# SBUF layout reordered: float32r operand buffers grouped together, and the start-up, early and late scratch overlays rearranged around a fixed gap

A Trainium2 kernel in raw Bass, reviewed for correctness before it was run.

## The reference

~~~python
import numpy as np
import jax
import jax.numpy as jnp
def _softmax(x, axis=-1):
    return jax.nn.softmax(x, axis=axis)
def _gelu(x):
    return jax.nn.gelu(x, approximate=True)
def _silu(x):
    return jax.nn.silu(x)
def _sigmoid(x):
    return jax.nn.sigmoid(x)
def _layernorm(x, axis=-1, eps=1e-05):
    m = jnp.mean(x, axis=axis, keepdims=True)
    v = jnp.var(x, axis=axis, keepdims=True)
    return (x - m) / jnp.sqrt(v + eps)
def _scatter_add(tgt, idx, src, axis=0):
    return tgt.at[idx].add(src)
def _segment_sum(src, seg, n):
    return jax.ops.segment_sum(src, seg, n)
kernel_name = 'mk_adaln_d1_jaxref_r2_60d3a0'
def setup_inputs(seed: int=0):
    np.random.seed(seed)
    _w = jnp.asarray
    def _L0_attn_setup():
        import jax, jax.numpy as jnp
        import numpy as np
        EMBED_DIM = 512
        NUM_HEADS = 16
        HEAD_DIM = EMBED_DIM // NUM_HEADS
        def _feature_map(x):
            return jax.nn.elu(x) + 1.0
        def _split_heads(x, bsz, seq_len):
            return x.reshape(bsz, seq_len, NUM_HEADS, HEAD_DIM).transpose(0, 2, 1, 3)
        key = jax.random.key(seed)
        ks = jax.random.split(key, 9)
        s = 0.02
        E = EMBED_DIM
        return {'hidden_states': jax.random.normal(ks[0], (4, 2048, E), dtype=jnp.float32), 'Wq': jax.random.normal(ks[1], (E, E), dtype=jnp.float32) * s, 'bq': jnp.zeros((E,), dtype=jnp.float32), 'Wk': jax.random.normal(ks[2], (E, E), dtype=jnp.float32) * s, 'bk': jnp.zeros((E,), dtype=jnp.float32), 'Wv': jax.random.normal(ks[3], (E, E), dtype=jnp.float32) * s, 'bv': jnp.zeros((E,), dtype=jnp.float32), 'Wo': jax.random.normal(ks[4], (E, E), dtype=jnp.float32) * s, 'bo': jnp.zeros((E,), dtype=jnp.float32)}
    _L0_attn_in = _L0_attn_setup()
    def _L0_ffn_setup():
        import jax, jax.numpy as jnp
        import numpy as np
        B, S, H, DV = (4, 2048, 512, 512)
        E, INNER, P, K = (8, 32, 8, 2)
        def _ln(v, g, b, eps=1e-05):
            m = jnp.mean(v, axis=-1, keepdims=True)
            var = jnp.var(v, axis=-1, keepdims=True)
            return (v - m) * jax.lax.rsqrt(var + eps) * g + b
        key = jax.random.key(seed)
        ks = jax.random.split(key, 8)
        sc = lambda d: 1.0 / np.sqrt(d)
        return {'x': jax.random.normal(ks[0], (B, S, H), jnp.float32), 'Wv': jax.random.normal(ks[1], (DV, H), jnp.float32) * sc(H), 'bv': jnp.zeros((DV,), jnp.float32), 'Wg': jax.random.normal(ks[2], (E, DV), jnp.float32) * sc(DV), 'bg': jnp.zeros((E,), jnp.float32), 'Wp': jax.random.normal(ks[3], (E, P, DV), jnp.float32) * sc(DV), 'alpha': jnp.zeros((), jnp.float32), 'g_r': jnp.ones((E,), jnp.float32), 'b_r': jnp.zeros((E,), jnp.float32), 'g_c': jnp.ones((E,), jnp.float32), 'b_c': jnp.zeros((E,), jnp.float32), 'W1': jax.random.normal(ks[4], (E, INNER, DV), jnp.float32) * sc(DV), 'b1': jnp.zeros((E, INNER), jnp.float32), 'W2': jax.random.normal(ks[5], (E, DV, INNER), jnp.float32) * sc(INNER), 'b2': jnp.zeros((E, DV), jnp.float32)}
    _L0_ffn_in = _L0_ffn_setup()
    _L0_c = _w((lambda *s: np.random.randn(*s).astype(np.float32) * 0.05)(1, 512))
    _L0_wmod = _w((lambda *s: np.random.randn(*s).astype(np.float32) * 0.05)(512, 6 * 512) * 512 ** (-0.5))
    _d = {'L0_attn_hidden_states': _L0_attn_in['hidden_states'], 'L0_attn_Wq': _L0_attn_in['Wq'], 'L0_attn_bq': _L0_attn_in['bq'], 'L0_attn_Wk': _L0_attn_in['Wk'], 'L0_attn_bk': _L0_attn_in['bk'], 'L0_attn_Wv': _L0_attn_in['Wv'], 'L0_attn_bv': _L0_attn_in['bv'], 'L0_attn_Wo': _L0_attn_in['Wo'], 'L0_attn_bo': _L0_attn_in['bo'], 'L0_ffn_Wv': _L0_ffn_in['Wv'], 'L0_ffn_bv': _L0_ffn_in['bv'], 'L0_ffn_Wg': _L0_ffn_in['Wg'], 'L0_ffn_bg': _L0_ffn_in['bg'], 'L0_ffn_Wp': _L0_ffn_in['Wp'], 'L0_ffn_alpha': _L0_ffn_in['alpha'], 'L0_ffn_g_r': _L0_ffn_in['g_r'], 'L0_ffn_b_r': _L0_ffn_in['b_r'], 'L0_ffn_g_c': _L0_ffn_in['g_c'], 'L0_ffn_b_c': _L0_ffn_in['b_c'], 'L0_ffn_W1': _L0_ffn_in['W1'], 'L0_ffn_b1': _L0_ffn_in['b1'], 'L0_ffn_W2': _L0_ffn_in['W2'], 'L0_ffn_b2': _L0_ffn_in['b2'], 'L0_c': _L0_c, 'L0_wmod': _L0_wmod}
    _x0 = _d['L0_attn_hidden_states']
    _d['L0_attn_hidden_states'] = jax.random.normal(jax.random.fold_in(jax.random.key(seed), 1), (1, 8192, 512), dtype=_x0.dtype)
    del _x0
    return _d
def reference(L0_attn_hidden_states, L0_attn_Wq, L0_attn_bq, L0_attn_Wk, L0_attn_bk, L0_attn_Wv, L0_attn_bv, L0_attn_Wo, L0_attn_bo, L0_ffn_Wv, L0_ffn_bv, L0_ffn_Wg, L0_ffn_bg, L0_ffn_Wp, L0_ffn_alpha, L0_ffn_g_r, L0_ffn_b_r, L0_ffn_g_c, L0_ffn_b_c, L0_ffn_W1, L0_ffn_b1, L0_ffn_W2, L0_ffn_b2, L0_c, L0_wmod):
    def _L0_attn_ref(hidden_states, Wq, bq, Wk, bk, Wv, bv, Wo, bo):
        import jax, jax.numpy as jnp
        import numpy as np
        EMBED_DIM = 512
        NUM_HEADS = 16
        HEAD_DIM = EMBED_DIM // NUM_HEADS
        def _feature_map(x):
            return jax.nn.elu(x) + 1.0
        def _split_heads(x, bsz, seq_len):
            return x.reshape(bsz, seq_len, NUM_HEADS, HEAD_DIM).transpose(0, 2, 1, 3)
        bsz, tgt_len, _ = hidden_states.shape
        q = _feature_map(hidden_states @ Wq.T + bq)
        k = _feature_map(hidden_states @ Wk.T + bk)
        v = hidden_states @ Wv.T + bv
        q = _split_heads(q, bsz, tgt_len)
        k = _split_heads(k, bsz, tgt_len)
        v = _split_heads(v, bsz, tgt_len)
        KV = jnp.einsum('bhsd,bhsm->bhmd', k, v)
        Z = 1.0 / (jnp.einsum('bhsd,bhd->bhs', q, k.sum(axis=2)) + 1e-06)
        attn = jnp.einsum('bhsd,bhmd,bhs->bshm', q, KV, Z)
        attn = attn.reshape(bsz, tgt_len, EMBED_DIM)
        return attn @ Wo.T + bo
    def _L0_ffn_ref(x, Wv, bv, Wg, bg, Wp, alpha, g_r, b_r, g_c, b_c, W1, b1, W2, b2):
        import jax, jax.numpy as jnp
        import numpy as np
        B, S, H, DV = (4, 2048, 512, 512)
        E, INNER, P, K = (8, 32, 8, 2)
        def _ln(v, g, b, eps=1e-05):
            m = jnp.mean(v, axis=-1, keepdims=True)
            var = jnp.var(v, axis=-1, keepdims=True)
            return (v - m) * jax.lax.rsqrt(var + eps) * g + b
        V = jnp.einsum('bsh,dh->bsd', x, Wv) + bv
        Vf = V.reshape(-1, DV)
        r = Vf @ Wg.T + bg
        pv = jnp.einsum('epd,nd->nep', Wp, Vf)
        c = jnp.sqrt(jnp.sum(pv * pv, axis=-1)) / np.sqrt(P)
        s = _ln(r, g_r, b_r) + jax.nn.sigmoid(alpha) * _ln(c, g_c, b_c)
        topv, sel = jax.lax.top_k(s, K)
        w = jax.nn.softmax(topv, axis=-1)
        delta = jnp.zeros_like(Vf)
        for e in range(E):
            h = jax.nn.silu(Vf @ W1[e].T + b1[e])
            out = h @ W2[e].T + b2[e]
            we = jnp.sum(jnp.where(sel == e, w, 0.0), axis=-1)
            delta = delta + out * we[:, None]
        return (Vf + delta).reshape(V.shape)
    x = L0_attn_hidden_states
    mod = (_silu(L0_c) @ L0_wmod).reshape(L0_c.shape[0], 6, 1, -1)
    sa, ca, ga, sb, cb, gb = (mod[:, 0], mod[:, 1], mod[:, 2], mod[:, 3], mod[:, 4], mod[:, 5])
    ga = (2 * (ga >= 0) - 1) * jnp.maximum(jnp.abs(ga), 0.25)
    gb = (2 * (gb >= 0) - 1) * jnp.maximum(jnp.abs(gb), 0.25)
    h = _layernorm(x, axis=-1) * (1 + ca) + sa
    x = x + ga * _L0_attn_ref(h, L0_attn_Wq, L0_attn_bq, L0_attn_Wk, L0_attn_bk, L0_attn_Wv, L0_attn_bv, L0_attn_Wo, L0_attn_bo)
    h = _layernorm(x, axis=-1) * (1 + cb) + sb
    x = x + gb * _L0_ffn_ref(h, L0_ffn_Wv, L0_ffn_bv, L0_ffn_Wg, L0_ffn_bg, L0_ffn_Wp, L0_ffn_alpha, L0_ffn_g_r, L0_ffn_b_r, L0_ffn_g_c, L0_ffn_b_c, L0_ffn_W1, L0_ffn_b1, L0_ffn_W2, L0_ffn_b2)
    return x
_drawn_inputs = setup_inputs
def setup_inputs(seed=0):
    import zlib
    import numpy as np
    out = dict(_drawn_inputs(seed))
    spreads = {'L0_attn_bq': (0.0, 2.0),
     'L0_attn_bk': (0.0, 2.0),
     'L0_attn_bv': (0.0, 0.56),
     'L0_attn_bo': (0.0, 0.294),
     'L0_ffn_bv': (0.0, 0.1),
     'L0_ffn_bg': (0.0, 0.404),
     'L0_ffn_g_r': (1.0, 0.548),
     'L0_ffn_b_r': (0.0, 0.344),
     'L0_ffn_g_c': (1.0, 0.6),
     'L0_ffn_b_c': (0.0, 0.485),
     'L0_ffn_b1': (0.0, 0.689),
     'L0_ffn_b2': (0.0, 0.431)}
    factors = {'L0_attn_Wq': 21.946, 'L0_attn_Wk': 8.0, 'L0_attn_Wv': 8.0, 'L0_attn_Wo': 4.293}
    for name, (base, spread) in spreads.items():
        noise = np.random.default_rng([zlib.crc32(name.encode()), seed]).standard_normal(out[name].shape)
        drawn = base * np.exp(spread * noise) if base else spread * noise
        out[name] = jnp.asarray(drawn.astype(out[name].dtype))
    for name, factor in factors.items():
        out[name] = (out[name] * factor).astype(out[name].dtype)
    return out
~~~

## The kernel before

This version passed the check below.

Parts that the change does not touch are left out, as marked.

~~~python
from contextlib import ExitStack
import concourse.bass as bass
from concourse import mybir
ALU = mybir.AluOpType
ACT = mybir.ActivationFunctionType
AX = mybir.AxisListType
F32 = mybir.dt.float32
F32R = mybir.dt.float32r
P = 128
D = 512
KB = D // P
HEADS = 16
DH = D // HEADS
E = 8
INNER = 32
PD = 8
HID = E * INNER
PV = E * PD
C = HID + PV + E
CG = C // DH + 1
EPS = 1e-5
SMALL_LOADS = 15
WARM_UP = 10
SENTINEL = -3.0e38
TAKEN = -3.3e38
PREP = {0: ["bq", ""], 13: ["sb", ""], 17: ["gb", ""], 19: ["", "cat0"], 20: ["", "cat1"], 21: ["", "cat2"],
        22: ["", "cat3"], 24: ["", "fv0"], 25: ["u0", ""], 27: ["", "fv1"], 28: ["u1", ""], 30: ["", "fv2"], 31: ["u2", ""],
        33: ["", "fv3"], 34: ["u3", ""], 36: ["bc", ""], 38: ["", "bfv"], 40: ["", "w20"], 42: ["", "w21"],
        44: ["", "v0"], 45: ["", "v1"], 46: ["", "v2"], 47: ["", "v3"], 48: ["", "bv"], 50: ["", "ga"], 52: ["", "o0"],
        53: ["", "o1"], 54: ["", "o2"], 55: ["", "o3"]}
PREP_STEPS = 57
MOD2_LOADS = {-1: 0, 1: 1, 6: 2, 9: 3}
def f32(ap):
    return ap.bitcast(F32)
def wait_count(eng, sem, n):
    if not isinstance(n, int) or n > 0:
        eng.wait_ge(sem, n)
def sweep_tiles(step, first, last):
    for i in range(first, last + 1):
        step(i, i % 2)
def sweep_pairs(step, first, last):
    for j in range(first, last + 1):
        step(j)
def prep_job(i, n):
    return [j for j in PREP.get(i, [])[n:n + 1] if j]
def live(t, tiles):
    return not isinstance(t, int) or 0 <= t < tiles
def strided(ap, j):
    return ap.rearrange("p (i j d) -> p i j d", i=KB, j=KB)[:, :, j, :]
def landed(t, slot):
    return (t - slot) * 8 + 16
def bounced(t, slot):
    return (t - slot) * 8
def regrouped(t, slot):
    return (t - slot) * 32
def build(nc, x, Wq, bq, Wk, bk, Wv, bv, Wo, bo, fWv, fbv, Wg, bg, Wp, alpha, g_r, b_r, g_c, b_c,
          W1, b1, W2, b2, c, wmod, out):
    T = x.shape[1] // P
    assert T % 2 == 0 and T > PREP_STEPS
    J = T // 2
    xt = x.rearrange("a (t p) d -> (a t p) d", p=P)
    ot = out.rearrange("a (t p) d -> (a t p) d", p=P)
    x2_dram = nc.dram_tensor("x2_scratch", [T * P, D], F32, kind="Internal").ap()
    xn_dram = nc.dram_tensor("xn_scratch", [T * P, D], F32, kind="Internal").ap()
    q_dram = nc.dram_tensor("q_scratch", [T * P, D], F32, kind="Internal").ap()
    def rows(i):
        return bass.ds(i * P, P)
    ctx = ExitStack()
    with ctx:
        def sb(name, shape, dt=F32, stack=ctx):
            return stack.enter_context(nc.sbuf_tensor(name, shape, dt))
        def sem(name):
            return ctx.enter_context(nc.semaphore(name))
        ps = ctx.enter_context(nc.psum_tensor("ps", [P, 8, D], F32))
        ident = sb("ident", [P, P])
        headmask = sb("headmask", [P, P])
        ones = sb("ones", [P, P])
        neg_half = sb("neg_half", [P, 8])
        half = sb("half", [P, 2 * E])
        raw_v = sb("raw_v", [P, KB, D])
        bo_ga = sb("bo_ga", [P, D])
        bvp_col = sb("bvp_col", [P, KB])
        rt = sb("rt", [P, 5, E])
        al = sb("al", [P, 4])
        mod_turn = sb("mod_turn", [P, 2, P])
        mod_turn4 = sb("mod_turn4", [P, 2, P])
        ca1_col = sb("ca1_col", [P, KB])
        ca4_col = sb("ca4_col", [P, KB])
        ks_acc = sb("ks_acc", [P, D])
        c_col = sb("c_col", [P, 3, KB])
        wvT = sb("wvT", [P, KB, D])
        woT = raw_v
        sb_col = sb("sb_col", [P, KB])
        cb1_col = sb("cb1_col", [P, KB])
        small = sb("small", [P, 2])
        qf = sb("qf", [P, 2, D])
        out_t = qf
        xin = sb("xin", [P, 2, D])
        stats = sb("stats", [P, 2, 6])
        mv = sb("mv", [P, 2, 2])
        veps = sb("veps", [P, 2])
        rstd = sb("rstd", [P, 2])
        xn = sb("xn", [P, 2, D])
        xT_hi = sb("xT_hi", [P, 2, D], F32R)
        xT_lo = sb("xT_lo", [P, 2, D], F32R)
        first = ExitStack()
        raw_k = sb("raw_k", [P, KB, D], F32, first)
        raw_q = sb("raw_q", [P, KB, D], F32, first)
        mod1 = sb("mod1", [P, D], F32, first)
        wm_in = sb("wm_in", [P, 2, KB, D], F32, first)
        first.close()
        v_hi = sb("v_hi", [P, KB, D], F32R)
        v_lo = sb("v_lo", [P, KB, D], F32R)
        c_hi = sb("c_hi", [P, KB, C], F32R)
        c_lo = sb("c_lo", [P, KB, C], F32R)
        w2_hi = sb("w2_hi", [P, 2, D], F32R)
        w2_lo = sb("w2_lo", [P, 2, D], F32R)
        b2st = sb("b2st", [P, 2, D], F32R)
        acc_fv = sb("acc_fv", [P, D])
        bf_row = sb("bf_row", [P, C])
        early = ExitStack()
        raw_o = sb("raw_o", [P, KB * D], F32, early)
        raw_fv = sb("raw_fv", [P, KB, D], F32, early)
        raw_cat = sb("raw_cat", [P, CG, P], F32, early)
        raw_w2 = sb("raw_w2", [P, 2, D], F32, early)
        col_in = sb("col_in", [P, 2, P], F32, early)
        col_turn = sb("col_turn", [P, 2, P], F32, early)
        fbv_row = sb("fbv_row", [P, D], F32, early)
        b2raw = sb("b2raw", [P, D], F32, early)
        bcat = sb("bcat", [P, C], F32, early)
        acc_v = sb("acc_v", [P, D], F32, early)
        mod2 = sb("mod2", [P, 4, D], F32, early)
        wtmp = sb("wtmp", [P, 2, D], F32, early)
        catT = sb("catT", [P, KB, CG * DH], F32, early)
        acc_c = sb("acc_c", [P, C], F32, early)
        wk_hi = sb("wk_hi", [P, KB, D], F32R, early)
        wk_lo = sb("wk_lo", [P, KB, D], F32R, early)
        bk_row = sb("bk_row", [P, D], F32, early)
        xq = sb("xq", [P, 2, D], F32, early)
        exp_k = sb("exp_k", [P, 2, D], F32, early)
        zk = sb("zk", [P, 2, D], F32, early)
        kf = zk
        wq_hi = sb("wq_hi", [P, KB, D], F32R, early)
        wq_lo = sb("wq_lo", [P, KB, D], F32R, early)
        bq_row = sb("bq_row", [P, D], F32, early)
        xn_hi = sb("xn_hi", [P, 2, D], F32R, early)
        xn_lo = sb("xn_lo", [P, 2, D], F32R, early)
        k_hi = sb("k_hi", [P, 2, D], F32R, early)
        k_lo = sb("k_lo", [P, 2, D], F32R, early)
        zq = qf
        exp_q = sb("exp_q", [P, 2, D], F32, early)
        early.close()
        late = ExitStack()
        q_in = sb("q_in", [P, 4 * D], F32, late)
        xb = sb("xb", [P, 2, 2, D], F32, late)
        ks_q = sb("ks_q", [P, P], F32, late)
        outer = sb("outer", [P, P], F32, late)
        x1 = sb("x1", [P, 6 * D], F32, late)
        qks = sb("qks", [P, 2, D], F32, late)
        x2q = sb("x2q", [P, 2, D], F32, late)
        den = sb("den", [P, 2, HEADS], F32, late)
        den_eps = sb("den_eps", [P, 2, HEADS], F32, late)
        zr = sb("zr", [P, 2, HEADS], F32, late)
        qz = sb("qz", [P, 2, D], F32, late)
        qTf = sb("qTf", [P, 2, D], F32, late)
        g_hi = sb("g_hi", [P, KB, D], F32R, late)
        g_lo = sb("g_lo", [P, KB, D], F32R, late)
        qT_hi = sb("qT_hi", [P, 2, D], F32R, late)
        qT_lo = sb("qT_lo", [P, 2, D], F32R, late)
        zf = sb("zf", [P, 2, C + E], F32, late)
        sq = sb("sq", [P, 2, PV], F32, late)
        th = sb("th", [P, 2, HID], F32, late)
        hz = sb("hz", [P, 2, HID], F32, late)
        c2 = sb("c2", [P, 2, E], F32, late)
        cn = sb("cn", [P, 2, E], F32, late)
        csum = sb("csum", [P, 2], F32, late)
        row_sum = sb("row_sum", [P, 2], F32, late)
        neg_mean = sb("neg_mean", [P, 2], F32, late)
        sq_sum = sb("sq_sum", [P, 2], F32, late)
        shift = sb("shift", [P, 2], F32, late)
        rsq = sb("rsq", [P, 2, 2, E], F32, late)
        rvar = sb("rvar", [P, 4], F32, late)
        rve = sb("rve", [P, 4], F32, late)
        rrs = sb("rrs", [P, 2, 2], F32, late)
        rcg = sb("rcg", [P, 2, 2, E], F32, late)
        s2 = sb("s2", [P, 2, 2, E], F32, late)
        s3 = sb("s3", [P, 2, E], F32, late)
        sx = sb("sx", [P, 2, 16], F32, late)
        m8 = sb("m8", [P, 2, 8], F32, late)
        top = sb("top", [P, 2, 8], F32, late)
        marked = sb("marked", [P, 2, 16], F32, late)
        sm = sb("sm", [P, 2, E], F32, late)
        ex = sb("ex", [P, 2, E], F32, late)
        wn = sb("wn", [P, 2, E], F32, late)
        wsum = sb("wsum", [P, 2], F32, late)
        winv = sb("winv", [P, 2], F32, late)
        wt = sb("wt", [P, 2, E], F32, late)
        aw = sb("aw", [P, 2, HID], F32, late)
        ws = sb("ws", [P, P], F32, late)
        aT_hi = sb("aT_hi", [P, 2, 2 * P], F32R, late)
        wT_hi = sb("wT_hi", [P, P], F32R, late)
        aT_lo = sb("aT_lo", [P, 2, 2 * P], F32R, late)
        mt = [x1[:, b * D:(b + 1) * D] for b in range(KB)]
        kvm = x1[:, 4 * D:5 * D].rearrange("p (b n) -> p b n", n=P)
        late.close()
        c_in = sem("c_in")
        wk_in = sem("wk_in")
        wq_in = sem("wq_in")
        silu_done = sem("silu_done")
        k_psum_turned = sem("k_psum_turned")
        q_psum_turned = sem("q_psum_turned")
        k_turned = sem("k_turned")
        q_turned = sem("q_turned")
        o_turned = sem("o_turned")
        bias_turned = sem("bias_turned")
        w_turned = sem("w_turned")
        ca_done = sem("ca_done")
        sa_psum = sem("sa_psum")
        mod1_done = sem("mod1_done")
        rows_kept = sem("rows_kept")
        wma_in = [sem(f"wma_in{b}") for b in range(KB)]
        wmv_in = [sem(f"wmv_in{v}") for v in range(4)]
        bias_in = sem("bias_in")
        v_in = sem("v_in")
        o_in = sem("o_in")
        fv_in = sem("fv_in")
        cat_in = sem("cat_in")
        w2_in = sem("w2_in")
        rows_in = sem("rows_in")
        b2_zeroed = sem("b2_zeroed")
        rows_cleared = sem("rows_cleared")
        pool_const = sem("pool_const")
        pool_step = sem("pool_step")
        dve_const = sem("dve_const")
        dve_step = sem("dve_step")
        c_exp = sem("c_exp")
        al_exp = sem("al_exp")
        mod2_done = sem("mod2_done")
        mod4_turned = sem("mod4_turned")
        acc_step = sem("acc_step")
        wlo_done = sem("wlo_done")
        cat_done = sem("cat_done")
        m_block = sem("m_block")
        kv_cleared = sem("kv_cleared")
        mt_dve = sem("mt_dve")
        mt_act = sem("mt_act")
        kvm_done = sem("kvm_done")
        ksq_done = sem("ksq_done")
        b_cleared = sem("b_cleared")
        prep_psum = sem("prep_psum")
        prep_hi = sem("prep_hi")
        prep_taken = sem("prep_taken")
        prep_tmp = sem("prep_tmp")
        weights_ready = sem("weights_ready")
        x_in = [sem("x_in0"), sem("x_in1")]
        stats_done = sem("stats_done")
        mv_done = sem("mv_done")
        veps_done = sem("veps_done")
        rstd_done = sem("rstd_done")
        xn_done = sem("xn_done")
        xnh_done = sem("xnh_done")
        xnl_done = sem("xnl_done")
        xTb_done = sem("xTb_done")
        xTh_done = sem("xTh_done")
        xTl_done = sem("xTl_done")
        k_psum = sem("k_psum")
        zk_done = sem("zk_done")
        rk_done = sem("rk_done")
        ek_done = sem("ek_done")
        kf_done = sem("kf_done")
        kh_done = sem("kh_done")
        kl_done = sem("kl_done")
        ks_done = sem("ks_done")
        m_done = sem("m_done")
        q_psum = sem("q_psum")
        zq_done = sem("zq_done")
        rq_done = sem("rq_done")
        eq_done = sem("eq_done")
        qf_done = sem("qf_done")
        q_out = [sem("q_out0"), sem("q_out1")]
        xn_out = [sem("xn_out0"), sem("xn_out1")]
        xq_in = [sem("xq_in0"), sem("xq_in1")]
        bx_in = sem("bx_in")
        q_back = sem("q_back")
        qks_done = sem("qks_done")
        den_done = sem("den_done")
        deneps_done = sem("deneps_done")
        zr_done = sem("zr_done")
        qz_done = sem("qz_done")
        xb_done = sem("xb_done")
        neg_mean_done = sem("neg_mean_done")
        sq_sum_done = sem("sq_sum_done")
        bveps_done = sem("bveps_done")
        brstd_done = sem("brstd_done")
        shift_done = sem("shift_done")
        hz_done = sem("hz_done")
        csum_done = sem("csum_done")
        cc_done = sem("cc_done")
        rsq_done = sem("rsq_done")
        rvar_done = sem("rvar_done")
        rve_done = sem("rve_done")
        rrs_done = sem("rrs_done")
        rcg_done = sem("rcg_done")
        s2_done = sem("s2_done")
        s3_done = sem("s3_done")
        sx_done = sem("sx_done")
        m8_done = sem("m8_done")
        sm_done = sem("sm_done")
        top_done = sem("top_done")
        ex_done = sem("ex_done")
        marked_done = sem("marked_done")
        wn_done = sem("wn_done")
        wsum_done = sem("wsum_done")
        winv_done = sem("winv_done")
        wt_done = sem("wt_done")
        wth_done = sem("wth_done")
        aw_done = sem("aw_done")
        qT_done = sem("qT_done")
        qTh_done = sem("qTh_done")
        qTl_done = sem("qTl_done")
        o_psum = sem("o_psum")
        x1_done = sem("x1_done")
        x2_done = sem("x2_done")
        x2T_psum = sem("x2T_psum")
        x2T_turned = sem("x2T_turned")
        x2_out = [sem("x2_out0"), sem("x2_out1")]
        x2_back = [sem("x2_back0"), sem("x2_back1")]
        x2Th_done = sem("x2Th_done")
        x2Tl_done = sem("x2Tl_done")
        f_psum = sem("f_psum")
        zf_done = sem("zf_done")
        sq_done = sem("sq_done")
        th_done = sem("th_done")
        c2_done = sem("c2_done")
        cn_done = sem("cn_done")
        aT_psum = sem("aT_psum")
        aTh_done = sem("aTh_done")
        aTl_done = sem("aTl_done")
        y_v_done = sem("y_v_done")
        y_psum = sem("y_psum")
        fin_done = sem("fin_done")
        stored = [sem("stored0"), sem("stored1")]
        def q_of(j):
            return q_in[:, j % 2 * 2 * D:(j % 2 + 1) * 2 * D]
        def x1_of(j, h):
            return x1[:, (j % 3 * 2 + h) * D:(j % 3 * 2 + h + 1) * D]
        bank_xT = ps[:, 4, :]
        bank_k, bank_q = ps[:, 6, :], ps[:, 7, :]
        bank_qaT, bank_x2T = ps[:, 4, :], ps[:, 2, :]
        def bank_y(h):
            return ps[:, h, :]
        def bank_v(j, h):
            return (bank_o(1), bank_x2T)[h] if j == J - 1 else bank_y(h)
        FIRST_TURNED, LAST_TURNED = 3, J - 2
        two_aT = ps[:, 4:6, 0:2 * P]
        def by_pe(j):
            return j < FIRST_TURNED or j > LAST_TURNED
# ... lines 358 to 361 left out
        JOBS = ["sa", "bk"]
        BANK = {"sa": 0, "bk": 2}
        K_BANK, Q_BANK = (5, 6, 7, 2), (3, 5, 7, 4)
# ... lines 365 to 368 left out
        IN_LOOP = len(JOBS)
        JOBS += ["ks", "kv", "g0", "g1", "g2", "g3"]
        BANK.update(zip(JOBS[IN_LOOP:], (5, 6, 0, 1, 3, 4)))
        JOB = {j: n for n, j in enumerate([j for j in JOBS if j[0] != "o" and j[:2] != "w2"])}
        SUMMED = {j: n for n, j in enumerate([j for step_jobs in PREP.values() for j in step_jobs
                                              if j[:3] == "cat" or j[:2] == "fv" or j[:1] in ("u", "v")])}
        W_TURNS = {j: n for n, j in enumerate([j for step_jobs in PREP.values() for j in step_jobs
                                               if j[:3] == "cat" or j[:2] == "w2" or j[:1] in ("o", "v")])}
        TAKE = {j: n for n, j in enumerate([j for j in JOBS if j not in SUMMED])}
# ... lines 378 to 385 left out
        HI_JOBS = (["k0", "k1", "k2", "k3", "q0", "q1", "q2", "q3"]
                   + [j for j in JOBS if j[:2] in ("fv", "w2") or j[0] == "u"] + ["g0", "g1", "g2", "g3"])
        HI = {j: n for n, j in enumerate(HI_JOBS)}
        TMP_JOBS = [j for j in HI_JOBS if j[0] in "fw"]
        TMP = {j: n for n, j in enumerate(TMP_JOBS)}
# ... lines 391 to 412 left out
        def _(sp):
# ... lines 414 to 528 left out
            def x2_load(j, h):
                sp.wait_ge(x2_out[h], 16 * (j - 2))
                wait_count(sp, x2T_turned, 2 * (j - 4) + h + 1)
                for i in range(KB):
                    sp.dma_start(x2q[DH * i:DH * (i + 1), h, :].rearrange("p (g f) -> p g f", f=P),
                                 x2_dram[rows(2 * j + h), i * P:(i + 1) * P].rearrange("(g t) f -> t g f", t=DH)).then_inc(x2_back[h], 16)
            def result_store(j, h):
# ... lines 536 to 557 left out
        def _(pool):
# ... lines 559 to 576 left out
            def step(i, s):
# ... lines 578 to 581 left out
                if live(i + 1, T):
                    pool.wait_ge(xnh_done, i + 2)
                    pool.wait_ge(xn_done, i + 2)
                    nc.gpsimd.tensor_tensor(moved(xn_lo[:, 1 - s, :], i + 1), kept(xn[:, 1 - s, :], i + 1),
                                            moved(f32(xn_hi[:, 1 - s, :]), i + 1), ALU.subtract).then_inc(xnl_done, 1)
                if live(i, T):
                    pool.wait_ge(kf_done, i + 1)
                    wait_count(pool, ks_done, i)
                    nc.gpsimd.tensor_tensor(ks_acc[:], ks_acc[:], kf[:, s, :], ALU.add).then_inc(ks_done, 1)
            def biased_x(j):
                pool.wait_ge(bx_in, 16 * (j + 1))
                wait_count(pool, x1_done, 2 * (j - 1))
                nc.gpsimd.tensor_tensor(xb[:, j % 2, :, :], xin[:], bo_ga[:].unsqueeze(1).to_broadcast([P, 2, D]),
                                        ALU.add).then_inc(xb_done, 1)
            def q_times_ks(j):
                pool.wait_ge(q_back, 64 * (j + 1))
                wait_count(pool, den_done, j)
                nc.gpsimd.tensor_tensor(qks[:].rearrange("p h (g f) -> p (h g) f", f=P),
                                        q_of(j).rearrange("p (n f) -> p n f", f=P),
                                        ks_q[:].unsqueeze(1).to_broadcast([P, 2 * KB, P]),
                                        ALU.mult).then_inc(qks_done, 1)
            def queries_low(j, h):
                pool.wait_ge(qTh_done, 2 * j + h + 1)
                nc.gpsimd.tensor_tensor(qT_lo[:, h, :], qTf[:, h, :], f32(qT_hi[:, h, :]), ALU.subtract).then_inc(qTl_done, 1)
            def probe_norms(j):
                pool.wait_ge(c2_done, j + 1)
# ... lines 608 to 627 left out
            q_times_ks(0)
            nc.gpsimd.memset(sx[:], SENTINEL).then_inc(b_cleared, 1)
            nc.gpsimd.memset(top[:], SENTINEL).then_inc(b_cleared, 1)
            nc.gpsimd.memset(ws[:], 0.0).then_inc(b_cleared, 1)
            q_times_ks(1)
# ... lines 633 to 666 left out
        def _(act):
# ... lines 668 to 675 left out
            def prepare(i, n):
                for j in prep_job(i, n):
# ... lines 678 to 681 left out
                    elif j[:2] == "fv":
                        hi_tmp(j, v_hi[:, b, :])
                    elif j[:2] == "w2":
                        hi_tmp(j, w2_hi[:, b, :])
# ... lines 686 to 690 left out
            def xT_high(i, s):
                act.wait_ge(xTb_done, i + 2)
                wait_count(act, xTl_done, i)
                wait_count(act, q_psum, i)
                nc.scalar.copy(xT_hi[:, 1 - s, :], bank_xT).then_inc(xTh_done, 1)
            def xn_high(i, s):
                act.wait_ge(xn_done, i + 1)
                wait_count(act, m_done, i - 1)
                wait_count(act, xnl_done, i - 1)
                nc.scalar.copy(moved(xn_hi[:, s, :], i), kept(xn[:, s, :], i)).then_inc(xnh_done, 1)
            def evacuate(banks, turn, b, raw_turned, done):
                act.wait_ge(raw_turned, b + 1)
# ... lines 703 to 714 left out
            for b in range(KB):
                act.wait_ge(k_turned, b + 1)
                nc.scalar.activation(wk_hi[:, b, :], k_turn[b], ACT.Copy, scale=ca1_col[:, b:b + 1]).then_inc(prep_hi, 1)
            for b in range(KB):
                evacuate(Q_BANK, q_turn, b, q_psum_turned, q_turned)
            for b in range(KB):
                act.wait_ge(q_turned, b + 1)
                nc.scalar.activation(wq_hi[:, b, :], q_turn[b], ACT.Copy, scale=ca1_col[:, b:b + 1]).then_inc(prep_hi, 1)
            for n in range(2):
                nc.scalar.copy(wtmp[:, n, :], ps[:, n, :]).then_inc(rows_kept, 1)
            def step(i, s):
# ... lines 726 to 730 left out
                if live(i, T):
# ... lines 732 to 740 left out
                    wait_count(act, kl_done, i - 1)
                    nc.scalar.copy(k_hi[:, s, :], kf[:, s, :]).then_inc(kh_done, 1)
                if live(i + 1, T):
                    xn_high(i + 1, 1 - s)
                prepare(i, 1)
            sweep_tiles(step, 0, T - 1)
            def x2T_high(j, h):
# ... lines 748 to 754 left out
                wait_count(act, y_v_done, t - 1)
                nc.scalar.copy(xT_hi[:, h, :], bank_x2T).then_inc(x2Th_done, 1)
            def qT_high(j, h):
                t = 2 * j + h
                act.wait_ge(qT_done, j + 1)
                wait_count(act, o_psum, t - 1)
                wait_count(act, qTl_done, t - 1)
                nc.scalar.copy(qT_hi[:, h, :], qTf[:, h, :]).then_inc(qTh_done, 1)
            def den_plus_eps(j):
                act.wait_ge(den_done, j + 1)
                wait_count(act, zr_done, j)
                nc.scalar.activation(den_eps[:], den[:], ACT.Copy, bias=1e-6).then_inc(deneps_done, 1)
            def aT_high(j):
                act.wait_ge(aT_psum, j + 1)
                wait_count(act, y_psum, 2 * j)
                nc.scalar.copy(wT_hi[:], bank_qaT[:, 2 * P:3 * P])
                nc.scalar.copy(aT_hi[:], two_aT).then_inc(aTh_done, 1)
            def functions(j):
                act.wait_ge(zf_done, 2 * j + 2)
# ... lines 774 to 891 left out
        def _(dve):
# ... lines 893 to 926 left out
            def xT_low(i, s):
                dve.wait_ge(xTh_done, i + 1)
                wait_count(dve, q_psum, i - 1)
                nc.vector.tensor_tensor(xT_lo[:, s, :], bank_xT, f32(xT_hi[:, s, :]), ALU.subtract).then_inc(xTl_done, 1)
            statistics(0, 0)
            mean_var(0, 0)
# ... lines 933 to 981 left out
            for b in range(KB):
                low(f"k{b}", k_turn[b], ca1_col[:, b:b + 1], wk_hi[:, b, :], wk_lo[:, b, :]).then_inc(wlo_done, 1)
            statistics(1, 1)
            mean_var(1, 1)
# ... lines 986 to 990 left out
            def low_q(b):
                low(f"q{b}", q_turn[b], ca1_col[:, b:b + 1], wq_hi[:, b, :], wq_lo[:, b, :]).then_inc(wlo_done, 1)
            GA, SB, CB, GB = range(4)
            ga, gb = mod2[:, GA, :], mod2[:, GB, :]
# ... lines 995 to 1030 left out
            LOGITS = slice(HID + PV, C)
            def prepare(i, n):
                for j in prep_job(i, n):
# ... lines 1034 to 1077 left out
                    elif j[:2] == "fv":
                        tmp_low(j, v_lo[:, b, :], v_hi[:, b, :])
                        accumulate(acc_fv[:], bank(j), sb_col[:, b:b + 1], b == 0)
                    elif j[0] == "u":
                        low(j, bank(j)[:, 0:C], cb1_col[:, b:b + 1], c_hi[:, b, :], c_lo[:, b, :])
                        accumulate(acc_c[:], bank(j)[:, 0:C], sb_col[:, b:b + 1], False)
                    elif j == "bc":
# ... lines 1085 to 1088 left out
                        link(nc.vector.tensor_scalar(bcat[:, LOGITS], bcat[:, LOGITS], small[:, 1:2], None, ALU.subtract))
                        taken_by(nc.vector.tensor_tensor(bf_row[:], bank(j)[:, 0:C], bcat[:], ALU.add), j)
                    elif j == "bfv":
                        taken_by(nc.vector.tensor_tensor(b2raw[:], bank(j), b2raw[:], ALU.add), j)
# ... lines 1093 to 1114 left out
            def router_constants():
# ... lines 1116 to 1119 left out
                link(nc.vector.scalar_tensor_tensor(out=rt[:, 4, :], in0=rt[:, 3, :], scalar=al[:, 3:4], in1=rt[:, 0, :],
                                                    op0=ALU.mult, op1=ALU.add))
                nc.vector.tensor_copy(small[:, 0:1], bf_row[:, 0:1]).then_inc(weights_ready, 1)
            def q_biased(i, s):
                dve.wait_ge(q_psum, i + 1)
# ... lines 1125 to 1130 left out
            def step(i, s):
# ... lines 1132 to 1157 left out
                if live(i, T):
# ... lines 1159 to 1166 left out
                    wait_count(dve, m_done, i - 1)
                    nc.vector.tensor_tensor(k_lo[:, s, :], kf[:, s, :], f32(k_hi[:, s, :]), ALU.subtract).then_inc(kl_done, 1)
                prepare(i, 1)
                if i in (2, 4):
# ... lines 1171 to 1181 left out
            def denominators(j):
                dve.wait_ge(qks_done, j + 1)
                wait_count(dve, deneps_done, j)
                nc.vector.tensor_reduce(den[:].rearrange("p h n -> p (h n)"), qks[:].rearrange("p h (n d) -> p (h n) d", d=DH),
                                        AX.X, ALU.add).then_inc(den_done, 1)
            def inverses(j):
                dve.wait_ge(deneps_done, j + 1)
                wait_count(dve, qz_done, j)
                nc.vector.reciprocal(zr[:], den_eps[:]).then_inc(zr_done, 1)
            def scaled_q(j):
                dve.wait_ge(zr_done, j + 1)
                wait_count(dve, qT_done, j)
                nc.vector.tensor_tensor(
                    qz[:].rearrange("p h (n d) -> p (h n) d", d=DH),
                    q_of(j).rearrange("p (n d) -> p n d", d=DH),
                    zr[:].rearrange("p h n -> p (h n)").unsqueeze(2).to_broadcast([P, 2 * HEADS, DH]),
                    ALU.mult).then_inc(qz_done, 1)
            def residual(j, h):
# ... lines 1200 to 1202 left out
                wait_count(dve, neg_mean_done, t - 1)
                nc.vector.scalar_tensor_tensor(out=x1_of(j, h), in0=bank_o(h), scalar=1.0, in1=xb[:, j % 2, h, :],
                                               op0=ALU.mult, op1=ALU.add,
                                               accum_out=row_sum[:, h:h + 1]).then_inc(x1_done, 1)
            def x2T_low(j, h):
                t = 2 * j + h
                dve.wait_ge(x2Th_done, t + 1)
                nc.vector.tensor_tensor(xT_lo[:, h, :], bank_x2T, f32(xT_hi[:, h, :]), ALU.subtract).then_inc(x2Tl_done, 1)
            def turned_x2(j, h):
                dve.wait_ge(x2_back[h], 64 * (j - 2))
                dve.wait_ge(x2Tl_done, 2 * j + h)
                nc.vector.transpose(bank_x2T.rearrange("p (j g t) -> p g j t", j=KB, g=KB),
                                    x2q[:, h, :].rearrange("p (g j f) -> p g j f", g=KB, j=KB)).then_inc(x2T_turned, 1)
            def qT_low(j, h):
                t = 2 * j + h
                dve.wait_ge(qTh_done, t + 1)
                nc.vector.tensor_tensor(qT_lo[:, h, :], qTf[:, h, :], f32(qT_hi[:, h, :]), ALU.subtract).then_inc(qTl_done, 1)
            def turned_q(j):
                dve.wait_ge(qz_done, j + 1)
                wait_count(dve, qTl_done, 2 * j)
                nc.vector.transpose(qTf[:].rearrange("p h (j g t) -> p h g j t", j=KB, g=KB),
                                    qz[:].rearrange("p h (g j f) -> p h g j f", g=KB, j=KB)).then_inc(qT_done, 1)
            def aT_low(j):
                dve.wait_ge(aTh_done, j + 1)
                nc.vector.tensor_tensor(aT_lo[:], two_aT, f32(aT_hi[:]), ALU.subtract).then_inc(aTl_done, 1)
            def biased(j, h):
                t = 2 * j + h
                dve.wait_ge(f_psum, t + 1)
                wait_count(dve, th_done, j)
                nc.vector.tensor_tensor(zf[:, h, 0:C], bank_f(h), bf_row[:], ALU.add).then_inc(zf_done, 1)
            def probes(j):
                dve.wait_ge(sq_done, j + 1)
# ... lines 1235 to 1264 left out
            def scores(j):
# ... lines 1266 to 1271 left out
                dve.wait_ge(s3_done, j + 1)
                nc.vector.tensor_tensor(sx[:, :, 0:E], s3[:], bias_row.unsqueeze(1).to_broadcast([P, 2, E]),
                                        ALU.add).then_inc(sx_done, 1)
                dve.wait_ge(sx_done, j + 1)
                for h in range(2):
                    nc.vector.max(m8[:, h, :], sx[:, h, 0:E]).then_inc(m8_done, 1)
                dve.wait_ge(m8_done, 2 * j + 2)
                nc.vector.tensor_copy(top[:, :, 0:2], m8[:, :, 0:2]).then_inc(top_done, 1)
                nc.vector.tensor_tensor(sm[:], sx[:, :, 0:E], over(m8[:, :, 0], [P, 2, E]), ALU.subtract).then_inc(sm_done, 1)
                dve.wait_ge(top_done, j + 1)
                for h in range(2):
                    nc.vector.match_replace(marked[:, h, 0:14], top[:, h, :], sx[:, h, 0:14], TAKEN).then_inc(marked_done, 1)
            def weights(j):
                dve.wait_ge(ex_done, j + 1)
# ... lines 1286 to 1313 left out
            for i in range(KB):
                nc.vector.tensor_copy(ks_q[quarter(i), :], bank("ks")[quarter(i), i * P:(i + 1) * P]).then_inc(ksq_done, 1)
            dve.wait_ge(ksq_done, KB)
            taken_by(nc.vector.tensor_tensor(groups(outer[:]), groups(ks_q[:]), over(bvp_col[:], [P, KB, DH]), ALU.mult), "ks")
            scaled_moment(0)
            scaled_moment(2)
# ... lines 1320 to 1324 left out
            for i in range(KB):
                last = nc.vector.tensor_tensor(kvm[quarter(i), :, quarter(i)],
                                               bank("kv").rearrange("p (b n) -> p b n", n=P)[quarter(i), :, quarter(i)],
                                               groups(outer[:])[quarter(i)], ALU.add)
            taken_by(last, "kv")
            scaled_q(0)
# ... lines 1331 to 1450 left out
        def _(pe):
# ... lines 1452 to 1521 left out
            SUMS = {"ga": 0, "gb": 3}
            def prepare(i, n):
                for j in prep_job(i, n):
# ... lines 1525 to 1555 left out
                    elif j == "bfv":
                        pe.wait_ge(acc_step, SUMMED["u3"] + 1)
                        sum_rows(j, acc_fv[:])
            def step(i, s):
                if live(i, T):
# ... lines 1561 to 1563 left out
                    wait_count(pe, zk_done, i)
                    three(bank_k, [(xT_hi[:, s, b * P:(b + 1) * P], xT_lo[:, s, b * P:(b + 1) * P],
                                    wk_hi[:, b, :], wk_lo[:, b, :]) for b in range(KB)], True, True,
                          xTl_done, i + 1).then_inc(k_psum, 1)
                if i == 0:
# ... lines 1569 to 1578 left out
            def moment(i, s):
# ... lines 1580 to 1585 left out
                for b in range(KB):
                    blk = slice(b * P, (b + 1) * P)
                    last = three(ps[:, b, :], [(xn_hi[:, s, blk], xn_lo[:, s, blk], k_hi[:, s, :], k_lo[:, s, :])],
                                 first, final)
                    if final:
# ... lines 1591 to 1593 left out
            def q_product(i, s):
                if i == 0:
                    pe.wait_ge(wlo_done, 2 * KB)
                wait_count(pe, zq_done, i)
                three(bank_q, [(xT_hi[:, s, b * P:(b + 1) * P], xT_lo[:, s, b * P:(b + 1) * P],
                                wq_hi[:, b, :], wq_lo[:, b, :]) for b in range(KB)], True, True).then_inc(q_psum, 1)
            sweep_tiles(step, 0, T - 1)
            pe.wait_ge(ks_done, T)
# ... lines 1602 to 1614 left out
            def out_product(j, h, between=None):
# ... lines 1616 to 1618 left out
                if h == 0:
                    wait_count(pe, aTl_done, j - 2)
                three(bank_o(h), [(qT_hi[:, h, b * P:(b + 1) * P], qT_lo[:, h, b * P:(b + 1) * P],
                                g_hi[:, b, :], g_lo[:, b, :]) for b in range(KB)], True, True,
                      qTl_done, t + 1, ["g0", "g1", "g2", "g3"] if t == 0 else None, between).then_inc(o_psum, 1)
            def x2_blocks(h):
                return [(xT_hi[:, h, b * P:(b + 1) * P], xT_lo[:, h, b * P:(b + 1) * P]) for b in range(KB)]
            def fused_product(j, h):
                t = 2 * j + h
# ... lines 1628 to 1631 left out
            def value_product(j, h):
# ... lines 1633 to 1638 left out
                else:
                    wait_count(pe, fin_done, t - 1)
                three(bank_v(j, h), [(*a, v_hi[:, b, :], v_lo[:, b, :]) for b, a in enumerate(x2_blocks(h))],
                      True, False).then_inc(y_v_done, 1)
            def expert_product(j, h):
                t = 2 * j + h
                pe.wait_ge(aTh_done, j + 1)
                nc.tensor.matmul(bank_v(j, h), wT_hi[:], b2st[:, h, :], start=False, stop=False)
                three(bank_v(j, h), [(aT_hi[:, h, b * P:(b + 1) * P], aT_lo[:, h, b * P:(b + 1) * P],
                                   w2_hi[:, b, :], w2_lo[:, b, :]) for b in range(2)], False, True,
                      aTl_done, j + 1).then_inc(y_psum, 1)
# ... lines 1650 to 1704 left out
_INS = ["L0_attn_hidden_states", "L0_attn_Wq", "L0_attn_bq", "L0_attn_Wk", "L0_attn_bk", "L0_attn_Wv",
# ... lines 1706 to 1708 left out
def kernel(**inputs):
# ... lines 1710 to 1715 left out
    for name in _INS:
# ... lines 1717 to 1720 left out
        args.append(nc.dram_tensor(f"in_{name}_dram", a.shape, _mybir.dt.from_np(a.dtype), kind="ExternalInput").ap())
    shape = inputs["L0_attn_hidden_states"].shape
    args.append(nc.dram_tensor("out_0_dram", shape, _mybir.dt.float32, kind="ExternalOutput").ap())
# ... lines 1724 to 1727 left out
~~~

## The change

The change reorders the SBUF allocations so that the float32r matmul operands (`c_*`, `w2_*`, `b2st`, `v_*`, `xT_*`, then `wk_*`, `wq_*`, `k_*`, `xn_*`) lie next to each other, with the late operands `aT_*`, `wT_hi`, `qT_*`, `g_*` on top of the early ones. A spacer, `late_gap` of `LATE_GAP` bytes, keeps `q_in`, `xb`, `x1`, `qks` and the buffers after them up to `qTf` over the same early scratch as before. No instruction, semaphore or loop changes, and the SBUF footprint is meant to stay the same.

~~~diff
--- before.py
+++ after.py
@@ -20,8 +20,9 @@
 CG = C // DH + 1
 EPS = 1e-5
 SMALL_LOADS = 15
 WARM_UP = 10
+LATE_GAP = 9280
 SENTINEL = -3.0e38
 TAKEN = -3.3e38
 PREP = {0: ["bq", ""], 13: ["sb", ""], 17: ["gb", ""], 19: ["", "cat0"], 20: ["", "cat1"], 21: ["", "cat2"],
         22: ["", "cat3"], 24: ["", "fv0"], 25: ["u0", ""], 27: ["", "fv1"], 28: ["u1", ""], 30: ["", "fv2"], 31: ["u2", ""],
@@ -100,26 +101,34 @@
         mv = sb("mv", [P, 2, 2])
         veps = sb("veps", [P, 2])
         rstd = sb("rstd", [P, 2])
         xn = sb("xn", [P, 2, D])
-        xT_hi = sb("xT_hi", [P, 2, D], F32R)
-        xT_lo = sb("xT_lo", [P, 2, D], F32R)
         first = ExitStack()
         raw_k = sb("raw_k", [P, KB, D], F32, first)
         raw_q = sb("raw_q", [P, KB, D], F32, first)
         mod1 = sb("mod1", [P, D], F32, first)
         wm_in = sb("wm_in", [P, 2, KB, D], F32, first)
         first.close()
-        v_hi = sb("v_hi", [P, KB, D], F32R)
-        v_lo = sb("v_lo", [P, KB, D], F32R)
+        acc_fv = sb("acc_fv", [P, D])
+        bf_row = sb("bf_row", [P, C])
         c_hi = sb("c_hi", [P, KB, C], F32R)
         c_lo = sb("c_lo", [P, KB, C], F32R)
         w2_hi = sb("w2_hi", [P, 2, D], F32R)
         w2_lo = sb("w2_lo", [P, 2, D], F32R)
         b2st = sb("b2st", [P, 2, D], F32R)
-        acc_fv = sb("acc_fv", [P, D])
-        bf_row = sb("bf_row", [P, C])
+        v_hi = sb("v_hi", [P, KB, D], F32R)
+        v_lo = sb("v_lo", [P, KB, D], F32R)
+        xT_hi = sb("xT_hi", [P, 2, D], F32R)
+        xT_lo = sb("xT_lo", [P, 2, D], F32R)
         early = ExitStack()
+        wk_hi = sb("wk_hi", [P, KB, D], F32R, early)
+        wk_lo = sb("wk_lo", [P, KB, D], F32R, early)
+        wq_hi = sb("wq_hi", [P, KB, D], F32R, early)
+        wq_lo = sb("wq_lo", [P, KB, D], F32R, early)
+        k_hi = sb("k_hi", [P, 2, D], F32R, early)
+        k_lo = sb("k_lo", [P, 2, D], F32R, early)
+        xn_hi = sb("xn_hi", [P, 2, D], F32R, early)
+        xn_lo = sb("xn_lo", [P, 2, D], F32R, early)
         raw_o = sb("raw_o", [P, KB * D], F32, early)
         raw_fv = sb("raw_fv", [P, KB, D], F32, early)
         raw_cat = sb("raw_cat", [P, CG, P], F32, early)
         raw_w2 = sb("raw_w2", [P, 2, D], F32, early)
@@ -132,42 +141,25 @@
         mod2 = sb("mod2", [P, 4, D], F32, early)
         wtmp = sb("wtmp", [P, 2, D], F32, early)
         catT = sb("catT", [P, KB, CG * DH], F32, early)
         acc_c = sb("acc_c", [P, C], F32, early)
-        wk_hi = sb("wk_hi", [P, KB, D], F32R, early)
-        wk_lo = sb("wk_lo", [P, KB, D], F32R, early)
         bk_row = sb("bk_row", [P, D], F32, early)
         xq = sb("xq", [P, 2, D], F32, early)
         exp_k = sb("exp_k", [P, 2, D], F32, early)
         zk = sb("zk", [P, 2, D], F32, early)
         kf = zk
-        wq_hi = sb("wq_hi", [P, KB, D], F32R, early)
-        wq_lo = sb("wq_lo", [P, KB, D], F32R, early)
         bq_row = sb("bq_row", [P, D], F32, early)
-        xn_hi = sb("xn_hi", [P, 2, D], F32R, early)
-        xn_lo = sb("xn_lo", [P, 2, D], F32R, early)
-        k_hi = sb("k_hi", [P, 2, D], F32R, early)
-        k_lo = sb("k_lo", [P, 2, D], F32R, early)
         zq = qf
         exp_q = sb("exp_q", [P, 2, D], F32, early)
         early.close()
         late = ExitStack()
-        q_in = sb("q_in", [P, 4 * D], F32, late)
-        xb = sb("xb", [P, 2, 2, D], F32, late)
-        ks_q = sb("ks_q", [P, P], F32, late)
-        outer = sb("outer", [P, P], F32, late)
-        x1 = sb("x1", [P, 6 * D], F32, late)
-        qks = sb("qks", [P, 2, D], F32, late)
-        x2q = sb("x2q", [P, 2, D], F32, late)
-        den = sb("den", [P, 2, HEADS], F32, late)
-        den_eps = sb("den_eps", [P, 2, HEADS], F32, late)
-        zr = sb("zr", [P, 2, HEADS], F32, late)
-        qz = sb("qz", [P, 2, D], F32, late)
-        qTf = sb("qTf", [P, 2, D], F32, late)
+        aT_hi = sb("aT_hi", [P, 2, 2 * P], F32R, late)
+        wT_hi = sb("wT_hi", [P, P], F32R, late)
+        aT_lo = sb("aT_lo", [P, 2, 2 * P], F32R, late)
+        qT_hi = sb("qT_hi", [P, 2, D], F32R, late)
+        qT_lo = sb("qT_lo", [P, 2, D], F32R, late)
         g_hi = sb("g_hi", [P, KB, D], F32R, late)
         g_lo = sb("g_lo", [P, KB, D], F32R, late)
-        qT_hi = sb("qT_hi", [P, 2, D], F32R, late)
-        qT_lo = sb("qT_lo", [P, 2, D], F32R, late)
         zf = sb("zf", [P, 2, C + E], F32, late)
         sq = sb("sq", [P, 2, PV], F32, late)
         th = sb("th", [P, 2, HID], F32, late)
         hz = sb("hz", [P, 2, HID], F32, late)
@@ -184,23 +176,33 @@
         rrs = sb("rrs", [P, 2, 2], F32, late)
         rcg = sb("rcg", [P, 2, 2, E], F32, late)
         s2 = sb("s2", [P, 2, 2, E], F32, late)
         s3 = sb("s3", [P, 2, E], F32, late)
-        sx = sb("sx", [P, 2, 16], F32, late)
         m8 = sb("m8", [P, 2, 8], F32, late)
-        top = sb("top", [P, 2, 8], F32, late)
         marked = sb("marked", [P, 2, 16], F32, late)
         sm = sb("sm", [P, 2, E], F32, late)
         ex = sb("ex", [P, 2, E], F32, late)
         wn = sb("wn", [P, 2, E], F32, late)
         wsum = sb("wsum", [P, 2], F32, late)
         winv = sb("winv", [P, 2], F32, late)
         wt = sb("wt", [P, 2, E], F32, late)
         aw = sb("aw", [P, 2, HID], F32, late)
+        late_gap = sb("late_gap", [P, LATE_GAP // 4], F32, late)
+        q_in = sb("q_in", [P, 4 * D], F32, late)
+        xb = sb("xb", [P, 2, 2, D], F32, late)
+        ks_q = sb("ks_q", [P, P], F32, late)
+        outer = sb("outer", [P, P], F32, late)
+        x1 = sb("x1", [P, 6 * D], F32, late)
+        qks = sb("qks", [P, 2, D], F32, late)
+        x2q = sb("x2q", [P, 2, D], F32, late)
+        den = sb("den", [P, 2, HEADS], F32, late)
+        den_eps = sb("den_eps", [P, 2, HEADS], F32, late)
+        zr = sb("zr", [P, 2, HEADS], F32, late)
+        qz = sb("qz", [P, 2, D], F32, late)
+        qTf = sb("qTf", [P, 2, D], F32, late)
+        sx = sb("sx", [P, 2, 16], F32, late)
+        top = sb("top", [P, 2, 8], F32, late)
         ws = sb("ws", [P, P], F32, late)
-        aT_hi = sb("aT_hi", [P, 2, 2 * P], F32R, late)
-        wT_hi = sb("wT_hi", [P, P], F32R, late)
-        aT_lo = sb("aT_lo", [P, 2, 2 * P], F32R, late)
         mt = [x1[:, b * D:(b + 1) * D] for b in range(KB)]
         kvm = x1[:, 4 * D:5 * D].rearrange("p (b n) -> p b n", n=P)
         late.close()
         c_in = sem("c_in")
~~~

## The check

The check is the build for the chip, then a run in the instruction-level simulator with its race detector on. The run must end, and the outputs must be finite and agree with the reference within bounds. The ways it can end:

A. it passes
B. a data race: two accesses to the same memory (SBUF, PSUM or DRAM) that nothing orders, a PSUM bank conflict among them
C. a semaphore race: a wait that different increments can meet, or an increment or clear that is not ordered with a wait and can change what the wait sees
D. deadlock or hang: instructions wait on each other for ever, whether the build finds the cycle, the simulator stops, or the run times out
E. NaN or inf turns up in an output or on the way
F. wrong values: finite, but they differ from the reference by more than the check allows
G. a read of memory that was never written or still holds another tile's data, or an access out of bounds
H. the build refuses the kernel: no space, an operand or instruction that the hardware rules do not allow, or a check of the builder such as low-precision accumulation
I. the chip stops the program with an error

## The review, before the run

Only addresses change, so counts, banks, shapes and numerics are those of the passing version. What can break is a pair of buffers that newly share bytes. Offsets below are bytes per partition, each tensor rounded up to 32.

**Space.** The permanent buffers through `xn` take 37056 bytes. The block up to `early` takes 50720 in both versions, and `early` takes 124480. The peak is 212256 bytes, unchanged. It is below the 208 KiB that the Trainium skill's SBUF page gives as usable.

**The gap.** In the new `late`, `aw` ends at 39872. Adding 9280 gives 49152. The eight early operands occupy 4×8192 + 4×4096 = 49152, so `raw_o` starts there too. Everything from `q_in` to `qTf` therefore overlays `raw_o` through `wtmp` exactly as before. Safe.

**Late operands over early operands.** `aT_*`, `wT_hi` and `qT_*` (0–12800) lie on `wk_hi`/`wk_lo`. `g_hi` (12800–20992) lies on `wk_lo`/`wq_hi`, and `g_lo` (20992–29184) on `wq_hi`/`wq_lo`.
- The last readers are the k and q products of tile T-1 on PE. The k product belongs to the sweep, ahead of the post-loop jobs; the q product comes ahead of the g jobs.
- ACT writes `g_hi` from a g job's PSUM result, and DVE writes `g_lo` after `prep_hi`. The g jobs follow `sweep_tiles(step, 0, T - 1)` on PE. The Trainium skill's TensorE page says matmuls finish in program order.
- The old layout already relied on this kind of chain for `g_lo` over `wk_hi`. The call to `q_product` is not shown, but `xT_high` waiting on `q_psum` ≥ i fits one call per step.
- `qT_high` waits on `qT_done`, which lies behind the DVE work on `ks` and `kv`. Safe.

**`zf`, `sq`, `th`, `hz`, small router tiles, `aw`.** They now cover `wq_lo`, `k_hi` and `k_lo` (29184–39872). First writes come after `o_psum` or `f_psum`, later on PE than `moment(T-1)`, the last reader of `k_*`. Safe.

**`sx`, `top`, `ws`.** They move from `exp_k`/`zk` to 95616–96320, inside `wtmp` (92960–97056). Pool clears them right after `q_times_ks(0)`.
- The visible `wtmp` traffic is the start-up `rows_kept` copies and `TMP_JOBS`, which are the `fv` and `w2` jobs. The last is `w21` at step 42 of T = 64.
- `q_times_ks(0)` reads `ks_q`, so Pool must already be ordered after DVE's `ksq_done`. That follows DVE's last `tmp_low` read. Safe.

**Start-up region.** `first` spans 0–34816. `xT_*` now starts at 42528, so it stays clear.
- `acc_fv`, `bf_row` and most of `c_hi` lie on `raw_k`. `c_lo` lies on `raw_q`.
- `w2_hi` lies on `raw_q`/`mod1`. `w2_lo` lies on `mod1`/`wm_in`.
- `b2st` (22048–26144), `v_hi` and the first 480 bytes of `v_lo` lie on `wm_in`.
- Visible writes start at step 24 (`fv0`), 25 (`u0`), 36 (`bc`) and 40 (`w20`). `acc_fv` is overwritten at `b == 0`, so it needs no clearing.
- The last modulation load is issued at step 9, and `gb` is summed at step 17. Even if `wm_in` is the landing area, it is consumed before `fv0`. The old layout put `c_hi`/`c_lo` over `wm_in` at step 25, one step later.

**Least trusted place.** `b2st` formerly sat at 35072, clear of `first`, and its writer is not shown. If `b2_zeroed` marks a start-up clear of `b2st`, the `wm_in` loads now hit those bytes. That would be a race, or non-zero rows in the other half's slice.

The visible use argues otherwise. The `bfv` job adds over all of `b2raw[:]`, so `b2raw` itself must be cleared before its few rows land. `b2st` can only be finished after that addition at step 38.

**Uninitialised bytes.** The moved late tiles are each written before they are read, as before. `late_gap` is never accessed.

A 0.77, B 0.10, C 0.01, D 0.01, E 0.02, F 0.04, G 0.02, H 0.02, I 0.01.

Forecast: A.

## The result

The version passed the check. It also gave the right result on a Trainium2 chip.

## An earlier try

An earlier version of this change failed with a data race:

~~~text
RaceCondition: Single-core race (core 0)
WRITE(ws) without proper synchronization with prior op READ(k_lo) which is PE instruction #2403, but this WRITE is only synchronized with PE instructions through #2392.
Prior Instruction I-14072 :  PE Matmult out=[dt.float32@ps_set+1536:[[4096, 128], [1, 512]]] in=[dt.float32r@k_lo_set+512:[[1024, 128], [1, 512]], dt.float32r@xn_hi_set+896:[[1024, 128], [1, 128]]] start_tensor_calc=False stop_tensor_calc=False tile_size=(128, 128) tile_position=(0, 0) 
Current Instruction I-2243 :  PL Memset out=[dt.float32@ws_set:[[128, 128], [1, 128]]] mode=Const constant=0  update:S[b_cleared]++1
~~~

From that version to this one:

~~~diff
--- before.py
+++ after.py
@@ -15,19 +15,19 @@
 INNER = 32
 PD = 8
 HID = E * INNER
 PV = E * PD
 C = HID + PV + E
 CG = C // DH + 1
 EPS = 1e-5
 SMALL_LOADS = 15
 WARM_UP = 10
-LATE_GAP = 8192
+LATE_GAP = 9280
 SENTINEL = -3.0e38
 TAKEN = -3.3e38
 PREP = {0: ["bq", ""], 13: ["sb", ""], 17: ["gb", ""], 19: ["", "cat0"], 20: ["", "cat1"], 21: ["", "cat2"],
         22: ["", "cat3"], 24: ["", "fv0"], 25: ["u0", ""], 27: ["", "fv1"], 28: ["u1", ""], 30: ["", "fv2"], 31: ["u2", ""],
         33: ["", "fv3"], 34: ["u3", ""], 36: ["bc", ""], 38: ["", "bfv"], 40: ["", "w20"], 42: ["", "w21"],
         44: ["", "v0"], 45: ["", "v1"], 46: ["", "v2"], 47: ["", "v3"], 48: ["", "bv"], 50: ["", "ga"], 52: ["", "o0"],
         53: ["", "o1"], 54: ["", "o2"], 55: ["", "o3"]}
 PREP_STEPS = 57
 MOD2_LOADS = {-1: 0, 1: 1, 6: 2, 9: 3}
@@ -171,43 +171,43 @@
         sq_sum = sb("sq_sum", [P, 2], F32, late)
         shift = sb("shift", [P, 2], F32, late)
         rsq = sb("rsq", [P, 2, 2, E], F32, late)
         rvar = sb("rvar", [P, 4], F32, late)
         rve = sb("rve", [P, 4], F32, late)
         rrs = sb("rrs", [P, 2, 2], F32, late)
         rcg = sb("rcg", [P, 2, 2, E], F32, late)
         s2 = sb("s2", [P, 2, 2, E], F32, late)
         s3 = sb("s3", [P, 2, E], F32, late)
-        sx = sb("sx", [P, 2, 16], F32, late)
         m8 = sb("m8", [P, 2, 8], F32, late)
-        top = sb("top", [P, 2, 8], F32, late)
         marked = sb("marked", [P, 2, 16], F32, late)
         sm = sb("sm", [P, 2, E], F32, late)
         ex = sb("ex", [P, 2, E], F32, late)
         wn = sb("wn", [P, 2, E], F32, late)
         wsum = sb("wsum", [P, 2], F32, late)
         winv = sb("winv", [P, 2], F32, late)
         wt = sb("wt", [P, 2, E], F32, late)
         aw = sb("aw", [P, 2, HID], F32, late)
-        ws = sb("ws", [P, P], F32, late)
-        den = sb("den", [P, 2, HEADS], F32, late)
-        den_eps = sb("den_eps", [P, 2, HEADS], F32, late)
-        zr = sb("zr", [P, 2, HEADS], F32, late)
         late_gap = sb("late_gap", [P, LATE_GAP // 4], F32, late)
         q_in = sb("q_in", [P, 4 * D], F32, late)
         xb = sb("xb", [P, 2, 2, D], F32, late)
         ks_q = sb("ks_q", [P, P], F32, late)
         outer = sb("outer", [P, P], F32, late)
         x1 = sb("x1", [P, 6 * D], F32, late)
         qks = sb("qks", [P, 2, D], F32, late)
         x2q = sb("x2q", [P, 2, D], F32, late)
+        den = sb("den", [P, 2, HEADS], F32, late)
+        den_eps = sb("den_eps", [P, 2, HEADS], F32, late)
+        zr = sb("zr", [P, 2, HEADS], F32, late)
         qz = sb("qz", [P, 2, D], F32, late)
         qTf = sb("qTf", [P, 2, D], F32, late)
+        sx = sb("sx", [P, 2, 16], F32, late)
+        top = sb("top", [P, 2, 8], F32, late)
+        ws = sb("ws", [P, P], F32, late)
         mt = [x1[:, b * D:(b + 1) * D] for b in range(KB)]
         kvm = x1[:, 4 * D:5 * D].rearrange("p (b n) -> p b n", n=P)
         late.close()
         c_in = sem("c_in")
         wk_in = sem("wk_in")
         wq_in = sem("wq_in")
         silu_done = sem("silu_done")
         k_psum_turned = sem("k_psum_turned")
         q_psum_turned = sem("q_psum_turned")
~~~

## Why

Only addresses change, so the question is which buffers newly share bytes and whether the later writer is ordered after the last reader. Offsets below are bytes per partition, counted from the start of `early`/`late`.

**Pool-cleared tiles: the earlier try decides.** Pool issues `nc.gpsimd.memset(ws[:], 0.0)` right after `q_times_ks(0)`.
- In the earlier try `ws` sat after `aw`, at 40064–40576. `k_lo` spans 36864–40960 and its slot 1 begins at 38912, so `ws` lay in slot 1. The report agrees: PE reads `k_lo_set+512`, the first element of slot 1.
- The memset was ordered only after PE instructions through #2392, and the read was #2403. Pool's chain back to PE therefore ended before that `moment` matmul.
- Pool's path appears to run through `ks_q`: PE sums `ks_acc`, DVE copies it out with `ksq_done`, and Pool multiplies by `ks_q`. Nothing shown in that path has to follow the last key-value matmuls.
- `sx` and `top` then lay at 37312–37440 and 37504–37568, in slot 0 of `k_lo`. Their memsets come before that of `ws`, and the report does not name them. `T` is even, so tile T-1 uses slot 1 and slot 0 is last read a tile earlier; nothing shown says that these two raced.

**The cure.** `sx`, `top` and `ws` now follow `qTf`, at 95616–96320. That is inside `wtmp` (92960–97056), which in the lines shown ACT writes at `rows_kept`. DVE's work on the `fv` and `w2` jobs ends at step 42, ahead of `ksq_done`, so an order through DVE appears to be enough; the helper that reads `wtmp` is in lines left out. In the version before the change they lay on `exp_k` and `zk`, which the PE lines shown never read.

**`den`, `den_eps`, `zr`.** The earlier try had them at 40576–40960, also on slot 1 of `k_lo`. They are back between `x2q` and `qz`, over the same early scratch as in the version that passed. Whether they would have raced there was not run.

**The gap.** The eight early operands take 49152 bytes. `aw` ends at 39872, and `LATE_GAP = 9280` brings `q_in` to 49152, where `raw_o` starts. The six tiles moved past the gap take 128 + 64 + 512 + 3 × 128 = 1088 bytes, which is 9280 − 8192. Left at 8192, `q_in` would begin at 48064, on slot 1 of `xn_lo`, which `moment` reads (not run).

**What remains on `k_hi` and `k_lo`.** The tail of `th`, `hz`, the small router tiles and `aw` do. Their work follows `o_psum` (`row_sum`, which `residual` writes while reading `bank_o(h)`, and the statistics behind it) or `f_psum`, as in `dve.wait_ge(f_psum, t + 1)` for `biased`. The output and fused products come later on PE than `moment`, and matmuls complete in program order, as the review noted. So these tiles have the PE order that the memsets lacked.

**`g_hi`, `g_lo`, `qT_*`, `aT_*`.** They cover `wk_*` and `wq_*`, last read by the k and q products. The g results come from PE jobs after the sweep. `qT_high` waits on `qT_done`, behind DVE's work on `ks` and `kv`.

**Start-up overlay.** `acc_fv` and `bf_row` now lie on `raw_k`, and `b2st` on `wm_in`. The visible jobs write the first two from step 24 and step 36. The writer of `b2st` is in lines left out.

**Not settled.** The race detector reported no unordered overlap in the passing run. The evidence does not show the Pool wait on `ksq_done`, the exact chain up to #2392, or the chain that protects `b2st`.

## On a chip

This version gave the right result on a Trainium2 chip. One right run does not by itself exclude an order that depends on timing; for instance, the Trainium skill's GPSIMD page says consecutive Pool instructions are not a barrier between the eight Q7 cores. That this simulator's race detector models such an overlap is supported by nothing shown.

## The review in hindsight

The forecast was right, and one step carried most of it: "`sx`, `top`, `ws`. They move from `exp_k`/`zk` to 95616–96320, inside `wtmp`", closed by the order behind `ksq_done`. The earlier try shows that the place of `ws` mattered; its report does not name `sx` or `top`. The arithmetic for the gap also holds: 39872 + 9280 = 49152.

The separation from the other router tiles was sound too. `zf` to `aw` were cleared through `o_psum` and `f_psum`, which is a PE order, while the Pool memsets were cleared through DVE only.

One small gap is real. The review did not say that Pool's order behind PE can stop short of the last `moment` matmuls, so it did not explain why `ws` could not lie over slot 1 of `k_lo`, where the earlier try had put it. The doubt about `b2st` was reasonable and proved harmless, for reasons that the lines shown do not fully give.

## What to carry to other kernels

When overlaid buffers are moved, list for each tile its first writer and, on every engine, the last instruction that reads or writes the bytes beneath it, then follow that writer's waits back to each of those instructions. A chain that reaches the right engine at an earlier instruction does not cover the later ones, as #2392 did not cover #2403. Early initialisations such as a memset before a loop need their own line, because they can be issued well before the tile's main use and may have a shorter chain behind them. Where a spacer aligns two overlays, add the sizes again after every tile that moves across it.
